# Output tail: three of the sixteen quads moved from a VectorE pass to ScalarE scaling plus an accumulating store

A Trainium2 kernel in raw Bass, reviewed for correctness before it was run.

## The reference

~~~python
import numpy as np
import jax
import jax.numpy as jnp
def _softmax(x, axis=-1):
    return jax.nn.softmax(x, axis=axis)
def _gelu(x):
    return jax.nn.gelu(x, approximate=True)
def _silu(x):
    return jax.nn.silu(x)
def _sigmoid(x):
    return jax.nn.sigmoid(x)
def _layernorm(x, axis=-1, eps=1e-05):
    m = jnp.mean(x, axis=axis, keepdims=True)
    v = jnp.var(x, axis=axis, keepdims=True)
    return (x - m) / jnp.sqrt(v + eps)
def _scatter_add(tgt, idx, src, axis=0):
    return tgt.at[idx].add(src)
def _segment_sum(src, seg, n):
    return jax.ops.segment_sum(src, seg, n)
kernel_name = 'mk_cond_resid_d2_seqx_r4_4a3a72'
def setup_inputs(seed: int=0):
    np.random.seed(seed)
    _w = jnp.asarray
    def _rec_inputs():
        import jax
        import jax.numpy as jnp
        _rk = jax.random.key(seed)
        x = -1.394e-06 + 0.9999 * jax.random.normal(jax.random.fold_in(_rk, 1), (32, 64, 512), jnp.float32)
        _lenS = 64 - jax.random.randint(jax.random.fold_in(_rk, 7), (32,), 0, max(1, 64 // 4) + 1, jnp.int32)
        _lenS2 = 64 - jax.random.randint(jax.random.fold_in(_rk, 8), (32,), 0, max(1, 64 // 4) + 1, jnp.int32)
        cond_2048 = -0.00499425 + 1.0058 * jax.random.normal(jax.random.fold_in(_rk, 11), (32, 512), jnp.float32)
        return (x, cond_2048)
    x, cond_2048 = _rec_inputs()
    def _L0_cond_setup():
        import jax, jax.numpy as jnp
        import numpy as np
        B, T, D = (16, 128, 512)
        key = jax.random.key(seed)
        k0, k1, k2, k3 = jax.random.split(key, 4)
        scale = 1.0 / np.sqrt(D)
        return {'initial_state': jax.random.normal(k0, (B, D), jnp.float32), 'inputs': jax.random.normal(k1, (B, T, D), jnp.float32), 'W_ih': jax.random.normal(k2, (D, 3 * D), jnp.float32) * scale, 'W_hh': jax.random.normal(k3, (D, 3 * D), jnp.float32) * scale, 'b_ih': jnp.zeros((3 * D,), jnp.float32), 'b_hh': jnp.zeros((3 * D,), jnp.float32)}
    _L0_cond_all = _L0_cond_setup()
    _L0_cond_in = {k: v for k, v in _L0_cond_all.items() if k in ('W_ih', 'W_hh', 'b_ih', 'b_hh')}
    del _L0_cond_all
    def _L1_cond_setup():
        import jax, jax.numpy as jnp
        import numpy as np
        NUM_BLOCKS = 8
        NUM_LAYERS = 4
        EPS = 1e-06
        key = jax.random.key(seed)
        ks = jax.random.split(key, 6)
        B, S, H = (4, 1024, 512)
        inputs = jax.random.normal(ks[0], (B, S, H), dtype=jnp.float32)
        query_vectors = jax.random.normal(ks[1], (NUM_LAYERS, H), dtype=jnp.float32) * 0.01
        lim = float(np.sqrt(6.0 / (H + H)))
        Wk = jax.random.uniform(ks[2], (H, H), minval=-lim, maxval=lim, dtype=jnp.float32)
        Wo = jax.random.uniform(ks[3], (H, H), minval=-lim, maxval=lim, dtype=jnp.float32)
        rms_weight = jnp.ones((H,), dtype=jnp.float32)
        ln_gamma = jnp.ones((H,), dtype=jnp.float32)
        ln_beta = jnp.zeros((H,), dtype=jnp.float32)
        return {'inputs': inputs, 'layer_idx': 1, 'rms_weight': rms_weight, 'query_vectors': query_vectors, 'Wk': Wk, 'Wo': Wo, 'ln_gamma': ln_gamma, 'ln_beta': ln_beta}
    _L1_cond_all = _L1_cond_setup()
    _L1_cond_in = {k: v for k, v in _L1_cond_all.items() if k in ('rms_weight', 'Wk', 'Wo', 'ln_gamma', 'ln_beta')}
    del _L1_cond_all
    return {'x': x, 'cond_2048': cond_2048, 'L0_cond_W_ih': _L0_cond_in['W_ih'], 'L0_cond_W_hh': _L0_cond_in['W_hh'], 'L0_cond_b_ih': _L0_cond_in['b_ih'], 'L0_cond_b_hh': _L0_cond_in['b_hh'], 'L1_cond_rms_weight': _L1_cond_in['rms_weight'], 'L1_cond_Wk': _L1_cond_in['Wk'], 'L1_cond_Wo': _L1_cond_in['Wo'], 'L1_cond_ln_gamma': _L1_cond_in['ln_gamma'], 'L1_cond_ln_beta': _L1_cond_in['ln_beta']}
def reference(x, cond_2048, L0_cond_W_ih, L0_cond_W_hh, L0_cond_b_ih, L0_cond_b_hh, L1_cond_rms_weight, L1_cond_Wk, L1_cond_Wo, L1_cond_ln_gamma, L1_cond_ln_beta):
    import jax
    import jax.numpy as jnp
    def _L0_cond_ref(initial_state, inputs, W_ih, W_hh, b_ih, b_hh):
        import jax, jax.numpy as jnp
        import numpy as np
        B, T, D = (16, 128, 512)
        def cell(h, x):
            gi = x @ W_ih + b_ih
            gh = h @ W_hh + b_hh
            i_r, i_z, i_n = jnp.split(gi, 3, axis=-1)
            h_r, h_z, h_n = jnp.split(gh, 3, axis=-1)
            r = jax.nn.sigmoid(i_r + h_r)
            z = jax.nn.sigmoid(i_z + h_z)
            n = jnp.tanh(i_n + r * h_n)
            h_new = (1.0 - z) * n + z * h
            return (h_new, h_new)
        xs = jnp.swapaxes(inputs, 0, 1)
        _, hs = jax.lax.scan(cell, initial_state, xs)
        return jnp.swapaxes(hs, 0, 1)
    def _L1_cond_ref(inputs, layer_idx, rms_weight, query_vectors, Wk, Wo, ln_gamma, ln_beta):
        import jax, jax.numpy as jnp
        import numpy as np
        NUM_BLOCKS = 8
        NUM_LAYERS = 4
        EPS = 1e-06
        B, S, H = inputs.shape
        block_size = max(1, S // NUM_BLOCKS)
        n_blocks = S // block_size
        block_repr = inputs.reshape(B, n_blocks, block_size, H).sum(axis=2)
        keys = jnp.einsum('bnh,kh->bnk', block_repr, Wk)
        rms = jnp.sqrt(jnp.mean(keys * keys, axis=-1, keepdims=True) + EPS)
        keys = keys / rms * rms_weight
        q = query_vectors[layer_idx]
        scores = jnp.einsum('bnh,h->bn', keys, q)
        attn = jax.nn.softmax(scores, axis=-1)
        attended = jnp.einsum('bn,bnh->bh', attn, block_repr)
        attended = jnp.broadcast_to(attended[:, None, :], (B, S, H))
        proj = jnp.einsum('bsh,kh->bsk', attended, Wo)
        x = inputs + proj
        mu = jnp.mean(x, axis=-1, keepdims=True)
        var = jnp.mean((x - mu) ** 2, axis=-1, keepdims=True)
        out = (x - mu) / jnp.sqrt(var + EPS) * ln_gamma + ln_beta
        return out
    x = x + _L0_cond_ref(cond_2048, x, L0_cond_W_ih, L0_cond_W_hh, L0_cond_b_ih, L0_cond_b_hh)
    x = x + _L1_cond_ref(x, 1, L1_cond_rms_weight, cond_2048, L1_cond_Wk, L1_cond_Wo, L1_cond_ln_gamma, L1_cond_ln_beta)
    return x
_drawn_inputs = setup_inputs
def setup_inputs(seed=0):
    import zlib
    import numpy as np
    out = dict(_drawn_inputs(seed))
    spreads = {'L0_cond_b_ih': (0.0, 0.1),
     'L0_cond_b_hh': (0.0, 0.1),
     'L1_cond_rms_weight': (1.0, 0.2),
     'L1_cond_ln_gamma': (1.0, 0.2),
     'L1_cond_ln_beta': (0.0, 0.1)}
    factors = {}
    for name, (base, spread) in spreads.items():
        noise = np.random.default_rng([zlib.crc32(name.encode()), seed]).standard_normal(out[name].shape)
        drawn = base * np.exp(spread * noise) if base else spread * noise
        out[name] = jnp.asarray(drawn.astype(out[name].dtype))
    for name, factor in factors.items():
        out[name] = (out[name] * factor).astype(out[name].dtype)
    return out
~~~

## The kernel before

This version passed the check below.

Parts that the change does not touch are left out, as marked.

~~~python
from contextlib import ExitStack
import concourse.bass as bass
from concourse import mybir
F32 = mybir.dt.float32
F32R = mybir.dt.float32r
ALU = mybir.AluOpType
ACT = mybir.ActivationFunctionType
AX = mybir.AxisListType
B, T, D = 32, 64, 512
P = 128
NJ = D // P
G3 = 3 * P
Q = P // B
NQ = T // Q
S = 8
NB = T // S
NI = NQ // Q
EPS = 1e-6
def gru_block_attention(nc, x_tok_d, x_t_d, cond_d, w_ih_d, w_hh_d, b_ih_d, b_hh_rz_d, bias_d, recs_d, rows_d, wk_t_d,
                        wo_t_d, out):
    ctx = ExitStack()
    with ctx:
        def sb(name, shape, dt=F32):
            return ctx.enter_context(nc.sbuf_tensor(name, shape, dt))
        def pb(name):
            return ctx.enter_context(nc.psum_tensor(name, [P, 512], F32))
        def sem(name):
            return ctx.enter_context(nc.semaphore(name))
# ... lines 29 to 34 left out
        x1t = sb("x1t", [P, NQ, NJ, P])
        gcx = sb("gcx", [P, NQ, D])
        xt_hi = sb("xt_hi", [P, NJ, P], F32R)
        xt_lo = sb("xt_lo", [P, NJ, P], F32R)
# ... lines 39 to 70 left out
        score_n = sb("score_n", [P, 2, NJ])
        end = w_hh[:].rearrange("p k n -> p (k n)")
        small, probs = end[:, 27 * P:27 * P + 17], end[:, 27 * P + 17:27 * P + 17 + NB - 1]
        last_key, top, share = small[:, 0:2], small[:, 2:4], small[:, 4:6]
        last_var, last_rms, neg_max, prob_sum, top_max, denom = (small[:, c:c + 1] for c in range(6, 12))
        cp_sums, cp_const, inv, inv_d = small[:, 12:14], small[:, 14:15], small[:, 15:16], small[:, 16:17]
        att_first, att_t, cp, cp_t, cp_sq, cp_beta = (end[:, c * P:(c + 1) * P] for c in range(6))
        gcp_own, gcp_all, cross_own, rstd_of, stats_trash = (end[:, c * P:(c + 4) * P] for c in range(6, 26, 4))
        cross, var, rstd, rstd_tok, s2c = (end[:, 26 * P + c * NQ:26 * P + (c + 1) * NQ] for c in range(5))
        keys_wq, b_of_tok, last_hs, last_part = b_in[:, 0:D], b_in[:, D:D + P], b_in[:, D + P:D + 2 * P], b_in[:, D + 2 * P:D + 3 * P]
        gmask = b_in[:, 2 * D:3 * D].rearrange("p (j u) -> p j u", j=NJ)
        w_stage = gcx[:, 0:12, :].rearrange("p q n -> p (q n)").rearrange("p (k n) -> p k n", k=NJ)
        bias_in_rec = gcx[:, 12:14, :].rearrange("p q n -> p (q n)")[:, 0:6 * P]
        bias_rec = bias_in_rec[:, 0:D]
        zeros, rms_tok = gcx[:, 14, 0:P], gcx[:, 15, :]
        b_hh_rz = gi[:, 0, 0:2 * D].rearrange("p (j n) -> p j n", j=NJ)
        gates_ps, keys_ps = pb("gates_ps"), pb("keys_ps")
        gi_ps = [pb("gi_ps0"), pb("gi_ps1")]
        small_ps, third_ps, fourth_ps = pb("small_ps"), pb("third_ps"), pb("fourth_ps")
        first_ps = [pb("first_ps"), keys_ps, third_ps, fourth_ps]
        out_ps = [first_ps[0], third_ps, small_ps, gi_ps[1], gates_ps, gi_ps[0]]
        cross_ps = [keys_ps, gi_ps[0], keys_ps]
        parts_i = [(0,), (1,), (2, 3)]
        w_ih_in = [sem(f"w_ih_in{k}") for k in range(NJ)]
        w_hh_in = [sem(f"w_hh_in{k}") for k in range(NJ)]
        bias_in, consts_in, wk_in, wo_in, h0_in, b_in_loaded, x_first_in = (
            sem("bias_in"), sem("consts_in"), sem("wk_in"), sem("wo_in"), sem("h0_in"), sem("b_in_loaded"),
            sem("x_first_in"))
        x_t_in, x_tok_in, h_tok_in = sem("x_t_in"), sem("x_tok_in"), sem("h_tok_in")
        gi_moved = [sem("gi_moved0"), sem("gi_moved1")]
        zeros_made, made = sem("zeros_made"), sem("made")
        warmed, pe_warmed, bias_summed, first_laid, first_seeded = (
            sem("warmed"), sem("pe_warmed"), sem("bias_summed"), sem("first_laid"), sem("first_seeded"))
        wq_ready, beta_turned, gmask_made, step_made = (
            sem("wq_ready"), sem("beta_turned"), sem("gmask_made"), sem("step_made"))
        w_hi_ready, w_lo_ready, b_in_ready = sem("w_hi_ready"), sem("w_lo_ready"), sem("b_in_ready")
        x_hi_ready, x_lo_ready = sem("x_hi_ready"), sem("x_lo_ready")
        gi_done, gi_tok_ready = sem("gi_done"), sem("gi_tok_ready")
        gates_ready, ht_ready, seeded = sem("gates_ready"), sem("ht_ready"), sem("seeded")
        n_pre_ready = [sem("n_pre_ready0"), sem("n_pre_ready1")]
        rz_ready, n_ready, rh_ready = sem("rz_ready"), sem("n_ready"), sem("rh_ready")
        terms_ready, h_ready = sem("terms_ready"), sem("h_ready")
        x1t_ready, part_ready, beta_added = sem("x1t_ready"), sem("part_ready"), sem("beta_added")
        x1_ready, mean_ready, s2_ready, gcx_ready = sem("x1_ready"), sem("mean_ready"), sem("s2_ready"), sem("gcx_ready")
        turned_ready, br_ready, br_saved = sem("turned_ready"), sem("br_ready"), sem("br_saved")
        pre_step = sem("pre_step")
# ... lines 117 to 120 left out
            sem("keys_ready"), sem("key_sq_ready"), sem("key_dot_ready"), sem("key_var_ready"), sem("key_rms_ready"))
        last_keys_ready, last_dot_ready, last_sq_ready, last_sums_ready, last_var_ready, last_rms_ready = (
            sem("last_keys_ready"), sem("last_dot_ready"), sem("last_sq_ready"), sem("last_sums_ready"),
            sem("last_var_ready"), sem("last_rms_ready"))
        score_ready, scores_ps_ready, max_ready, probs_ready = (
            sem("score_ready"), sem("scores_ps_ready"), sem("max_ready"), sem("probs_ready"))
        top_step, share_ready, denom_step = sem("top_step"), sem("share_ready"), sem("denom_step")
        att_step, att_t_ready, first_proj_ready, last_proj_ready = (
            sem("att_step"), sem("att_t_ready"), sem("first_proj_ready"), sem("last_proj_ready"))
        cp_step, cp_ready, cp_t_ready, gcp_ready = sem("cp_step"), sem("cp_ready"), sem("cp_t_ready"), sem("gcp_ready")
        cp_squared, cp_beta_ready, cp_summed, cp_const_ready, s2c_ready = (
            sem("cp_squared"), sem("cp_beta_ready"), sem("cp_summed"), sem("cp_const_ready"),
            sem("s2c_ready"))
        gcp_laid, gcp_kept, cross_laid, cross_step = (
            sem("gcp_laid"), sem("gcp_kept"), sem("cross_laid"), sem("cross_step"))
        var_ready, std_ready, rstd_ready, rstd_spread, rstd_laid, rstd_kept = (
            sem("var_ready"), sem("std_ready"), sem("rstd_ready"), sem("rstd_spread"), sem("rstd_laid"), sem("rstd_kept"))
        u_laid, out_ready, out_stored = sem("u_laid"), sem("out_ready"), sem("out_stored")
        def wait(eng, s, value):
            if not (isinstance(value, int) and value <= 0):
                eng.wait_ge(s, value)
        def chunk(w, k, j):
            return w[:, k, :].rearrange("p (g j u) -> p j g u", g=3, j=NJ)[:, j]
        def gi_cols(j):
            return slice(j * G3, (j + 1) * G3)
        def gates_bank(t):
            return first_ps[t] if isinstance(t, int) and t < Q else gates_ps
        def by_step(tile):
            return tile.rearrange("p (c t) -> p c t", t=Q)
        def x1t_of(quad):
            return x1t[:, quad] if isinstance(quad, int) else x1t[:, bass.ds(quad, 1)].rearrange("p o k c -> p (o k) c")
        def gcx_of(quad):
            return gcx[:, quad] if isinstance(quad, int) else gcx[:, bass.ds(quad, 1)].rearrange("p o n -> p (o n)")
        def column(tile, quad):
            return tile[:, quad:quad + 1] if isinstance(quad, int) else tile[:, bass.ds(quad, 1)]
        def spread_rstd(eng, part):
            owns = parts_i[part]
            cols, size = slice(owns[0] * Q, (owns[-1] + 1) * Q), len(owns)
            mask = tok_of_b[:].rearrange("p (b t) -> p b t", t=Q)[:, None].broadcast_to([P, size, B, Q])
            scale = rstd[:, cols].rearrange("p (i t) -> p i t", i=size)[:, :, None].broadcast_to([P, size, B, Q])
            eng.tensor_tensor(rstd_of[:, owns[0] * P:(owns[-1] + 1) * P].rearrange("p (i b t) -> p i b t", i=size, t=Q),
                              mask, scale, ALU.mult).then_inc(rstd_spread, 1)
        block = ctx.enter_context(nc.Block())
        @block.sync
        def _(sp):
            def move_gi(i, s):
                idx, pos = i * S + s + 5, s + 5
                q, j = i * 2 + pos // Q, pos % Q
                slot, tok = (pos // Q) % 2, pos % 2
                wait(sp, gi_tok_ready, idx + 1 - Q)
                if j == 0 and not (isinstance(q, int) and q < 3):
                    wait(sp, x1t_ready, q - 1)
                sp.dma_start(gi[j * B:(j + 1) * B, slot, :], gi_tok[:, tok, :]).then_inc(gi_moved[tok], 16)
            def load_x_t(quad):
# ... lines 175 to 185 left out
            def steps(i, first=False, last=False):
                if last:
                    sp.wait_ge(wq_ready, 2)
                for s in range(S):
                    if first and s == 3:
                        sp.dma_start(wo_t[:], wo_t_d.rearrange("(k p) n -> p k n", p=P)).then_inc(wo_in, 16)
                    if first and s == 7:
                        sp.dma_start(wk_t[:], wk_t_d.rearrange("(k p) n -> p k n", p=P)).then_inc(wk_in, 16)
                    if s % Q == 0 and not last:
                        load_x_t(i * 2 + s // Q + 2)
                    if s % Q == 2:
                        load_x_tok(i * 2 + s // Q)
                    if not (last and i * S + s + 5 >= T):
                        move_gi(i, s)
                    if s % Q == Q - 1 and not (last and s == S - 1):
                        for j in range(NJ):
                            move_h(i * 2 + s // Q, s // Q, j)
# ... lines 203 to 230 left out
                sp.dma_start(recs[j * B:(j + 1) * B].rearrange("p c u -> p (c u)"),
                             recs_d[j:j + 1, :].broadcast_to([B, 4 * P])).then_inc(consts_in, 16)
            sp.dma_start(tok_consts[:].rearrange("p c n -> p (c n)"), rows_d[None, 0:2 * D].broadcast_to([P, 2 * D])
                         ).then_inc(consts_in, 16)
            sp.dma_start(rms_tok, rows_d[None, 2 * D:].broadcast_to([P, D])).then_inc(consts_in, 16)
            move_gi(0, -1)
            sp.wait_ge(w_lo_ready, NJ)
            sp.wait_ge(gates_ready, 1)
            steps(0, first=True)
            with sp.Fori(1, NB - 1) as i:
                steps(i)
            steps(NB - 1, last=True)
            for j in range(NJ):
                if j == 0:
                    sp.wait_ge(h_ready, 3 * T)
                    sp.wait_ge(x1_ready, NQ - 1)
                sp.dma_start(h_tok[:, j * P:(j + 1) * P], hist[j * B:(j + 1) * B, Q:S, :]).then_inc(h_tok_in, 16)
            for quad in range(NQ):
                sp.wait_ge(out_ready, quad + 1)
                sp.dma_start(out[:, quad, :], gcx[:, quad, :]).then_inc(out_stored, 16)
            sp.wait_ge(out_stored, 16 * NQ)
        @block.gpsimd
        def _(pool):
            pool.memset(ident[:], 0.0).then_inc(made, 1)
            pool.memset(same_b[:], 0.0).then_inc(made, 1)
            pool.memset(tok_of_b[:], 0.0).then_inc(made, 1)
            pool.memset(own_n[:], 0.0).then_inc(made, 1)
            pool.memset(half[:], -0.5).then_inc(made, 1)
            pool.memset(key_ss[:], 0.0).then_inc(made, 1)
            pool.memset(key_dot[:], 0.0).then_inc(made, 1)
            pool.wait_ge(made, 7)
            pool.affine_select(out=ident[:], in_=ident[:], compare_op=ALU.not_equal, fill=1.0, base=0,
                               pattern=[[-1, P]], channel_multiplier=1).then_inc(made, 1)
            for g in range(NJ):
                rows = slice(g * B, (g + 1) * B)
                v = same_b[rows, :].rearrange("p (j b) -> p j b", j=NJ)
                w = tok_of_b[rows, :].rearrange("p (b t) -> p b t", t=Q)
                pool.wait_ge(made, 8 + 3 * g)
                pool.affine_select(out=v, in_=v, compare_op=ALU.not_equal, fill=1.0, base=0,
# ... lines 270 to 280 left out
            pool.wait_ge(made, 8 + 3 * NJ)
            pool.wait_ge(b_in_loaded, 32)
            for j in range(NJ):
                rz_cols = b_in[:, j * G3 + P:(j + 1) * G3]
                pool.tensor_tensor(rz_cols, rz_cols, b_hh_rz[:, j, :], ALU.add).then_inc(b_in_ready, 1)
            pool.wait_ge(b_in_ready, NJ)
            pool.wait_ge(consts_in, 16 * (NJ + 2))
            pool.tensor_tensor(wq, wq, rms_tok, ALU.mult).then_inc(wq_ready, 1)
            pool.tensor_tensor(wq_rec, wq_rec, rms_rec, ALU.mult).then_inc(wq_ready, 1)
            with pool.Fori(1, NB) as i:
                save_block(i - 1)
            pool.wait_ge(gi_tok_ready, T - Q)
            pool.tensor_tensor(gmask, gamma_rec[:, None, :].broadcast_to([P, NJ, P]),
                               own_n[:, :, None].broadcast_to([P, NJ, P]), ALU.mult).then_inc(gmask_made, 1)
            pool.wait_ge(key_var_ready, 1)
            pool.tensor_tensor(key_rms[:], key_ss[:], half[:, 0:2], ALU.pow).then_inc(key_rms_ready, 1)
            pool.wait_ge(last_var_ready, 1)
            pool.tensor_tensor(last_rms, last_var, half[:, 0:1], ALU.pow).then_inc(last_rms_ready, 1)
        @block.scalar
        def _(act):
            def split_x(quad):
                wait(act, x_t_in, quad * 16)
                wait(act, gi_done, (quad - 1) * Q)
                act.activation(xt_hi[:], x1t_of(quad), ACT.Copy).then_inc(x_hi_ready, 1)
            act.wait_ge(zeros_made, 1)
            act.activation(scalar_warm[:], zeros[:, 0:1], ACT.Sigmoid).then_inc(warmed, 1)
            for k in range(NJ):
                if k == NJ - 1:
                    act.wait_ge(pe_warmed, Q + 1)
                    split_x(1)
                act.wait_ge(w_ih_in[k], 16)
                act.activation(w_ih_hi[:, k, :], w_stage[:, k, :], ACT.Copy).then_inc(w_hi_ready, 1)
            act.wait_ge(first_seeded, Q)
            act.activation(bhh_n[:], bias_rec[:, 3 * P:], ACT.Copy)
            def seed_n():
                act.activation(gates_ps[:, 3 * P:], bhh_n[:], ACT.Copy).then_inc(seeded, 1)
            def seed_rz(i, s, t):
                if s % Q == 0:
                    for tok in range(2):
                        wait(act, gi_moved[tok], (i * 2 + s // Q) * 32)
                first = (s % Q) * G3
                act.activation(gates_ps[:, P:3 * P], gi[:, (s // Q) % 2, first + P:first + G3], ACT.Copy
                               ).then_inc(seeded, 1)
            def square_keys(group):
# ... lines 325 to 328 left out
            def token_stats(quad, trash=third_ps[:]):
                wait(act, x1_ready, quad + 1)
                act.activation(trash, gcx_of(quad), ACT.Copy, scale=-1.0 / D, accum_out=column(x_mean, quad)
                               ).then_inc(mean_ready, 1)
                wait(act, mean_ready, quad + 1)
                act.activation(trash, gcx_of(quad), ACT.Square, bias=column(x_mean, quad),
                               accum_out=column(s2_tok, quad)).then_inc(s2_ready, 1)
            def add_beta(quad):
                if isinstance(quad, int) and quad == NQ - 1:
                    act.wait_ge(pre_step, 1)
                else:
                    wait(act, part_ready, quad + 1)
                tile = x1t_of(quad)
# ... lines 342 to 345 left out
            def sum_wo(first):
                act.wait_ge(wo_in, 16)
                for k in (first, first + 1):
                    ins = act.activation(wo_t[:, k, :], wo_t[:, k, :], ACT.Copy, accum_out=wo_sum[:, k:k + 1])
                ins.then_inc(wo_summed, 1)
            def centre_wo(first):
                if first == 0:
                    act.wait_ge(wo_summed, 2)
                    act.activation(wo_sum[:], wo_sum[:], ACT.Copy, scale=-1.0 / D).then_inc(wo_summed, 1)
                act.wait_ge(wo_summed, 3)
                for k in (first, first + 1):
# ... lines 357 to 365 left out
            def step(i, s, peeled=False, last=False):
# ... lines 367 to 385 left out
                if last and s == 6:
                    square_keys(1)
                    act.wait_ge(key_sq_ready, 2)
                if s % Q == 2 and not (peeled and s < Q):
                    token_stats(quad)
                if s % Q == 3 and not (peeled and s < Q) and not (last and s == S - 1):
                    add_beta(quad)
                if last and s < 2:
# ... lines 394 to 396 left out
                if last and s == 4:
                    act.wait_ge(mask_laid, 1)
                    act.activation(b_of_tok, small_ps[:, 0:P], ACT.Copy).then_inc(mask_ready, 1)
                if last and s == 5:
                    add_beta(NQ - 2)
# ... lines 402 to 419 left out
            act.wait_ge(share_ready, 1)
            act.activation(denom, prob_sum, ACT.Identity, scale=share[:, 0:1], bias=share[:, 1:2]
                           ).then_inc(denom_step, 1)
            act.activation(scalar_warm[:], half[:, 0:1], ACT.Sqrt, scale=-1.0).then_inc(warmed, 1)
            act.wait_ge(cp_ready, 1)
            act.wait_ge(last_sq_ready, 1)
            act.wait_ge(denom_step, 2)
            act.activation(cp_sq, cp, ACT.Square, scale=inv, accum_out=cp_sums[:, 0:1]).then_inc(cp_squared, 1)
            token_stats(NQ - 1, stats_trash)
            def root(part):
                owns = parts_i[part]
                cols = slice(owns[0] * Q, (owns[-1] + 1) * Q)
                act.wait_ge(var_ready, part + 1)
                act.activation(rstd[:, cols], var[:, cols], ACT.Sqrt).then_inc(std_ready, 1)
            def keep_rstd(part):
                owns = parts_i[part]
                act.wait_ge(rstd_laid, part + 1)
                act.activation(rstd_tok[:, owns[0] * Q:(owns[-1] + 1) * Q],
                               fourth_ps[:, P + owns[0] * Q:P + (owns[-1] + 1) * Q], ACT.Copy).then_inc(rstd_kept, 1)
            root(0)
            act.wait_ge(gcp_laid, 1)
            act.activation(gcp_all, gates_ps[:], ACT.Copy, scale=inv).then_inc(gcp_kept, 1)
            keep_rstd(0)
            root(1)
            act.wait_ge(s2_laid, 2)
            move_s2(NQ - Q, Q, fourth_ps, 4 * Q)
            keep_rstd(1)
            root(2)
            keep_rstd(2)
        @block.tensor
        def _(pe):
            def gi_chunk(idx, pos, quad, lo_last=False):
                tok, j = pos % 2, pos % Q
                if j == 0:
                    wait(pe, x_lo_ready, quad)
                wait(pe, gi_tok_ready, idx - 1 - Q)
                terms = ((xt_hi, w_ih_hi), (xt_hi, w_ih_lo), (xt_lo, w_ih_hi))
                order = [(k, a, w) for k in range(NJ) for a, w in terms]
                if lo_last:
                    order = [(k, a, w) for a, w in (terms[0], terms[2], terms[1]) for k in range(NJ)]
                for m, (k, a, w) in enumerate(order):
                    if lo_last and w is w_ih_lo:
                        pe.wait_ge(w_lo_ready, k + 1)
                    mm = pe.matmul(gi_ps[tok][:, 0:G3], a[:, k, :], w[:, k, gi_cols(j)], start=(m == 0),
                                   stop=(m == 3 * NJ - 1))
                mm.then_inc(gi_done, 1)
            def keys(group, part):
                if part == 0:
# ... lines 468 to 476 left out
            def step(i, s, first=False, last=False):
                t = i * S + s
                if not (isinstance(t, int) and t < Q):
                    wait(pe, seeded, t * 2 + 2 - 2 * Q)
                before = turned[:, (s - 1) % S, :]
# ... lines 482 to 489 left out
                mm.then_inc(gates_ready, 1)
                if not (last and t + 5 >= T):
                    gi_chunk(t + 5, s + 5, i * 2 + (s + 5) // Q)
                if last and 3 <= s < S - 1:
# ... lines 494 to 508 left out
            def keep_warm(times):
                for _ in range(times):
                    mm = pe.matmul(gates_ps[:], xt_hi[:, 0, :], xt_hi[:], start=True, stop=True)
                return mm
            keep_warm(7).then_inc(pe_warmed, 1)
            pe.wait_ge(x_first_in, 16)
# ... lines 515 to 520 left out
                        mm = pe.matmul(first_ps[t][j * B:(j + 1) * B, 0:G3], x1t[:, 0, k, t::Q],
                                       w_stage[:, k, gi_cols(j)], start=False, stop=False, skip_group_check=True)
                    if k == 1:
                        mm.then_inc(first_laid, 1)
            pe.wait_ge(made, 8 + 3 * NJ)
            pe.wait_ge(w_hi_ready, NJ)
            gi_chunk(Q, Q, 1, lo_last=True)
            for s in range(S):
                step(0, s, first=True)
            with pe.Fori(1, NB - 1) as i:
                for s in range(S):
                    step(i, s)
            for s in range(S):
                step(NB - 1, s, last=True)
            def lay_x1(quad):
                bank = out_ps[quad % len(out_ps)]
                if quad == NQ - 1:
                    pe.wait_ge(x1t_ready, NQ)
                if quad >= len(out_ps):
                    pe.wait_ge(out_ready, quad - len(out_ps) + 1)
                elif bank is gates_ps:
                    pe.wait_ge(gcp_kept, 1)
                elif bank is cross_ps[1]:
                    pe.wait_ge(cross_step, 4)
                v = bank[:].rearrange("p (j k u) -> p k j u", j=NJ, k=NJ)
                for k in range(NJ):
                    pe.matmul(v[:, k], x1t[:, quad, k, :], ident[:], is_transpose=True, start=(k == 0), stop=False,
                              skip_group_check=True)
            def recurrence_layout(dst, stationary, w):
                for k in range(NJ):
                    for j in range(NJ):
                        mm = pe.matmul(dst[j * B:(j + 1) * B, 0:P], stationary[:, k * B:(k + 1) * B],
                                       w[:, k, j * P:(j + 1) * P], start=(k == 0), stop=(k == NJ - 1))
                return mm
            pe.wait_ge(score_ready, 1)
            pe.matmul(fourth_ps[:, 0:NB], same_b[:], score_n[:].rearrange("p h n -> p (h n)"),
                      start=True, stop=True).then_inc(scores_ps_ready, 1)
            pe.wait_ge(s2_moved, 1)
# ... lines 559 to 591 left out
            def add_gcp(i, gs=range(Q)):
                pe.wait_ge(gcp_kept, 1)
                for g in gs:
                    rows = slice(g * B, (g + 1) * B)
                    pe.matmul(out_ps[(i * Q + g) % len(out_ps)][:], rstd_of[rows, i * P:(i + 1) * P],
                              gcp_all[rows, :], start=False, stop=True, skip_group_check=True,
                              tile_position=(g * B, 0)).then_inc(u_laid, 1)
            pe.wait_ge(cp_t_ready, 1)
            cross_sums(0, 0)
# ... lines 601 to 611 left out
            pe.wait_ge(s2_split, 2)
            pe.wait_ge(rstd_kept, 1)
            lay_s2(NQ - Q, Q, fourth_ps, 4 * Q)
            lay_x1(4)
# ... lines 616 to 624 left out
            lay_x1(9)
            pe.wait_ge(rstd_kept, 2)
            lay_rstd(2)
            lay_x1(10)
# ... lines 629 to 635 left out
        def _(dve):
# ... lines 637 to 639 left out
            def keep_gi(idx, pos):
# ... lines 641 to 643 left out
                dve.tensor_tensor(gi_tok[:, tok, :], gi_ps[tok][:, 0:G3], b_in[:, gi_cols(j)],
                                  ALU.add).then_inc(gi_tok_ready, 1)
            parts = (slice(0, B), slice(B, 2 * B), slice(2 * B, P))
            first, rest = parts[0], slice(B, P)
# ... lines 648 to 659 left out
            def add_turned(quad, slot):
                wait(dve, ht_ready, quad * (3 * Q) + 3 * Q + 3)
                tile = x1t_of(quad).rearrange("p k (b t) -> p (k b) t", t=Q)
                dve.tensor_tensor(tile, tile, turned[:, slot * Q:(slot + 1) * Q, :].rearrange("p t c -> p c t"),
                                  ALU.add).then_inc(x1t_ready, 1)
            def sum_steps(quad, slot):
                dve.tensor_reduce(parts_t[:, slot, :], x1t_of(quad).rearrange("p k (b t) -> p (k b) t", t=Q), AX.X,
                                  ALU.add).then_inc(part_ready, 1)
            def add_tokens(quad):
                wait(dve, x_tok_in, (quad + 1) * 16)
                wait(dve, h_tok_in, (quad + 1) * (16 * NJ))
                dve.tensor_tensor(gcx_of(quad), gcx_of(quad), h_tok[:], ALU.add).then_inc(x1_ready, 1)
            def centre_tokens(quad):
                wait(dve, s2_ready, quad + 1)
                dve.scalar_tensor_tensor(out=gcx_of(quad), in0=gcx_of(quad), scalar=column(x_mean, quad),
                                         in1=gamma_tok, op0=ALU.add, op1=ALU.mult).then_inc(gcx_ready, 1)
            def block_sum(nb):
                wait(dve, part_ready, nb * 2 + 2)
                wait(dve, br_saved, nb)
                dve.tensor_tensor(br_turned[:], parts_t[:, 0, :], parts_t[:, 1, :], ALU.add).then_inc(turned_ready, 1)
                wait(dve, turned_ready, nb + 1)
                dve.transpose(br_cur[:], br_turned[:]).then_inc(br_ready, 1)
            def keys_dot(group):
# ... lines 683 to 686 left out
                dve.tensor_tensor_reduce(keys_wq[rows, :], gi_ps[group][rows, :], wq[rows, :], 1.0, 0.0, ALU.mult,
                                         ALU.add, key_dot[rows, group:group + 1]).then_inc(key_dot_ready, 1)
            def score_keys():
                dve.wait_ge(key_rms_ready, 1)
# ... lines 691 to 695 left out
            def step(i, s, peeled=False, last=False):
# ... lines 697 to 708 left out
                for number, c in enumerate((first, rest)):
                    dve.tensor_tensor(n[:, c], r[:, c], i_n[:, c], ALU.add).then_inc(n_pre_ready[number], 1)
                dve.tensor_tensor(zh[:, rest], z[:, rest], before[:, rest], ALU.mult).then_inc(terms_ready, 1)
                if last and s == S - 1:
# ... lines 713 to 761 left out
                if last and s == 4:
                    dve.tensor_reduce(last_part, x1t[:, NQ - 1].rearrange("p k (b t) -> p (k b) t", t=Q), AX.X,
                                      ALU.add).then_inc(pre_step, 1)
                    split_s2(0, NQ - Q)
                if last and s == 5:
                    keys_dot(0)
                    dve.wait_ge(pre_step, 1)
                    dve.wait_ge(part_ready, NQ - 1)
                    dve.tensor_tensor(last_part, last_part, parts_t[:, 0, :], ALU.add).then_inc(pre_step, 1)
                if last and s == 6:
                    dve.wait_ge(ht_ready, 3 * T)
# ... lines 773 to 778 left out
                    dve.wait_ge(pre_step, 3)
                    dve.tensor_tensor(last_part, last_part, last_hs, ALU.add).then_inc(pre_step, 1)
            def split_s2(first, end_):
                dve.wait_ge(step_made, 1)
# ... lines 783 to 798 left out
            for t in range(Q):
                dve.wait_ge(first_laid, t + 1)
                dve.tensor_tensor(first_ps[t][:], first_ps[t][:], bias_rec, ALU.add).then_inc(first_seeded, 1)
            split_w(1)
            split_x(1)
# ... lines 804 to 817 left out
            dve.wait_ge(br_saved, NB - 1)
            dve.tensor_tensor(br_turned[:], last_part, turned[:, S - 1, :], ALU.add).then_inc(turned_ready, 1)
            dve.tensor_scalar(top[:, 0:1], neg_max, -1.0, None, ALU.mult).then_inc(top_step, 1)
            def att_block(nb):
                dve.wait_ge(att_step, nb)
                dve.scalar_tensor_tensor(out=att_first, in0=br_all[:, nb * P:(nb + 1) * P], scalar=probs[:, nb:nb + 1],
                                         in1=att_first, op0=ALU.mult, op1=ALU.add).then_inc(att_step, 1)
            dve.wait_ge(probs_ready, 1)
            dve.tensor_scalar(att_first, br_all[:, 0:P], probs[:, 0:1], None, ALU.mult).then_inc(att_step, 1)
# ... lines 827 to 851 left out
            dve.scalar_tensor_tensor(out=cp, in0=gi_ps[0][:, 0:P], scalar=share[:, 0:1], in1=cp,
                                     op0=ALU.mult, op1=ALU.add).then_inc(cp_ready, 1)
            dve.wait_ge(cp_ready, 1)
            dve.transpose(cp_t, cp).then_inc(cp_t_ready, 1)
# ... lines 856 to 867 left out
            def cross_own_sums(part):
                owns = parts_i[part]
                cols = slice(owns[0] * Q, (owns[-1] + 1) * Q)
                size = len(owns)
                own = cross_own[:, 0:size * P]
                dve.wait_ge(cross_laid, part + 1)
# ... lines 874 to 879 left out
                dve.tensor_reduce(cross[:, cols].rearrange("p (i t) -> p i t", i=size),
                                  own.rearrange("p (i b t) -> p i t b", i=size, t=Q), AX.X, ALU.add
                                  ).then_inc(cross_step, 1)
            def cross_part(part):
# ... lines 884 to 886 left out
                dve.scalar_tensor_tensor(out=var[:, cols], in0=cross[:, cols], scalar=inv_d, in1=s2c[:, cols],
                                         op0=ALU.mult, op1=ALU.add).then_inc(var_ready, 1)
            def inverse(part):
                owns = parts_i[part]
# ... lines 891 to 893 left out
                dve.wait_ge(rstd_ready, part + 1)
            def finish(quad):
                dve.wait_ge(gcx_ready, quad + 1)
                dve.wait_ge(u_laid, quad + 1)
                dve.wait_ge(rstd_kept, (1, 2, 3, 3)[quad // Q])
                dve.scalar_tensor_tensor(out=gcx[:, quad, :], in0=gcx[:, quad, :], scalar=rstd_tok[:, quad:quad + 1],
                                         in1=out_ps[quad % len(out_ps)][:], op0=ALU.mult, op1=ALU.add
                                         ).then_inc(out_ready, 1)
            add_tokens(NQ - 1)
            cross_own_sums(0)
            dve.wait_ge(cp_summed, 1)
            dve.tensor_reduce(cp_const, fourth_ps[:, 0:2], AX.X, ALU.add).then_inc(cp_step, 1)
            dve.wait_ge(cp_step, 2)
            dve.wait_ge(denom_step, 3)
            dve.tensor_scalar(cp_const, cp_const, 1.0 / D, EPS, ALU.mult, ALU.add).then_inc(cp_const_ready, 1)
            add_const(0, NQ - Q)
            cross_part(0)
            split_s2(NQ - Q, NQ)
            inverse(0)
            spread_rstd(dve, 0)
            cross_own_sums(1)
            cross_part(1)
            inverse(1)
            spread_rstd(dve, 1)
            finish(0)
            dve.wait_ge(beta_added, NQ)
            add_turned(NQ - 1, 1)
            finish(1)
            finish(2)
            dve.wait_ge(s2_moved, 2)
            add_const(NQ - Q, NQ)
            cross_own_sums(2)
            cross_part(2)
            finish(3)
            inverse(2)
            spread_rstd(dve, 2)
            for quad in range(Q, 2 * Q):
                finish(quad)
            centre_tokens(NQ - 1)
            for quad in range(2 * Q, NQ):
                finish(quad)
def kernel(**inputs):
    import numpy as _np
    import concourse.bacc as _bacc
    from concourse import mybir as _mybir
    from concourse.bass_utils import run_bass_kernel_spmd as _run
    nc = _bacc.Bacc("TRN2", target_bir_lowering=False, num_devices=1)
    x, cond = inputs["x"], inputs["cond_2048"]
    def by_chunk(a, gates):
        return a.reshape(-1, 3, NJ, P)[:, list(gates)].transpose(0, 2, 1, 3)
    b_hh = by_chunk(inputs["L0_cond_b_hh"], (0, 1, 2))[0]
    b_ih = by_chunk(inputs["L0_cond_b_ih"], (2, 0, 1)).reshape(NJ, G3)
    rms, gamma, beta = (inputs[f"L1_cond_{name}"] for name in ("rms_weight", "ln_gamma", "ln_beta"))
    laid_out = {
        "x_tok": x.reshape(B, NQ, Q, D).transpose(0, 2, 1, 3).reshape(P, NQ, D),
        "x_t": x.reshape(B, NQ, Q, NJ, NJ, B).transpose(3, 5, 1, 4, 0, 2).reshape(P, NQ * NJ, P),
        "cond": cond.reshape(B, NJ, P).transpose(1, 0, 2).reshape(P, P),
        "w_ih": by_chunk(inputs["L0_cond_W_ih"], (2, 0, 1)).reshape(D, 3 * D), "w_hh": inputs["L0_cond_W_hh"],
        "b_ih": b_ih,
# ... lines 953 to 962 left out
    for name, a in laid_out.items():
        a = _np.ascontiguousarray(a)
        arrays[f"in_{name}_dram"] = a
        args.append(nc.dram_tensor(f"in_{name}_dram", a.shape, _mybir.dt.from_np(a.dtype), kind="ExternalInput").ap())
    args.append(nc.dram_tensor("out_dram", (P, NQ, D), F32, kind="ExternalOutput").ap())
    gru_block_attention(nc, *args)
    r = _run(nc, [arrays], core_ids=[0])
    got = r.results[0]["out_dram"].reshape(B, Q, NQ, D)
    return _np.ascontiguousarray(got.transpose(0, 2, 1, 3)).reshape(B, T, D)
~~~

## The change

The last phase is bound by VectorE, which finishes every quad with one `scalar_tensor_tensor` over SBUF and PSUM. For quads 5, 7 and 10, ScalarE now scales `gcx` by `rstd_tok` and copies the PSUM bank into a free part of the old `w_hh` space. SP stores the scaled half and a GpSimd DMA with `accum_op=ALU.add` adds the copied half onto it in DRAM. The bank and store waits are renumbered, so `out_ready` counts only the quads that VectorE still finishes.

~~~diff
--- before.py
+++ after.py
@@ -90,8 +90,10 @@
         first_ps = [pb("first_ps"), keys_ps, third_ps, fourth_ps]
         out_ps = [first_ps[0], third_ps, small_ps, gi_ps[1], gates_ps, gi_ps[0]]
         cross_ps = [keys_ps, gi_ps[0], keys_ps]
         parts_i = [(0,), (1,), (2, 3)]
+        added_quads = (5, 7, 10)
+        laid_kept = [end[:, (28 + 4 * m) * P:(32 + 4 * m) * P] for m in range(len(added_quads))]
         w_ih_in = [sem(f"w_ih_in{k}") for k in range(NJ)]
         w_hh_in = [sem(f"w_hh_in{k}") for k in range(NJ)]
         bias_in, consts_in, wk_in, wo_in, h0_in, b_in_loaded, x_first_in = (
             sem("bias_in"), sem("consts_in"), sem("wk_in"), sem("wo_in"), sem("h0_in"), sem("b_in_loaded"),
@@ -135,8 +137,10 @@
             sem("gcp_laid"), sem("gcp_kept"), sem("cross_laid"), sem("cross_step"))
         var_ready, std_ready, rstd_ready, rstd_spread, rstd_laid, rstd_kept = (
             sem("var_ready"), sem("std_ready"), sem("rstd_ready"), sem("rstd_spread"), sem("rstd_laid"), sem("rstd_kept"))
         u_laid, out_ready, out_stored = sem("u_laid"), sem("out_ready"), sem("out_stored")
+        scaled_ready, laid_copied, scaled_stored, laid_stored = (
+            sem("scaled_ready"), sem("laid_copied"), sem("scaled_stored"), sem("laid_stored"))
         def wait(eng, s, value):
             if not (isinstance(value, int) and value <= 0):
                 eng.wait_ge(s, value)
         def chunk(w, k, j):
@@ -152,8 +156,12 @@
         def gcx_of(quad):
             return gcx[:, quad] if isinstance(quad, int) else gcx[:, bass.ds(quad, 1)].rearrange("p o n -> p (o n)")
         def column(tile, quad):
             return tile[:, quad:quad + 1] if isinstance(quad, int) else tile[:, bass.ds(quad, 1)]
+        def dve_outs(quad):
+            return quad + 1 - added_outs(quad)
+        def added_outs(quad):
+            return sum(q <= quad for q in added_quads)
         def spread_rstd(eng, part):
             owns = parts_i[part]
             cols, size = slice(owns[0] * Q, (owns[-1] + 1) * Q), len(owns)
             mask = tok_of_b[:].rearrange("p (b t) -> p b t", t=Q)[:, None].broadcast_to([P, size, B, Q])
@@ -245,11 +253,17 @@
                     sp.wait_ge(h_ready, 3 * T)
                     sp.wait_ge(x1_ready, NQ - 1)
                 sp.dma_start(h_tok[:, j * P:(j + 1) * P], hist[j * B:(j + 1) * B, Q:S, :]).then_inc(h_tok_in, 16)
             for quad in range(NQ):
-                sp.wait_ge(out_ready, quad + 1)
-                sp.dma_start(out[:, quad, :], gcx[:, quad, :]).then_inc(out_stored, 16)
-            sp.wait_ge(out_stored, 16 * NQ)
+                if quad in added_quads:
+                    sp.wait_ge(scaled_ready, added_outs(quad))
+                    sp.dma_start(out[:, quad, :], gcx[:, quad, :]).then_inc(scaled_stored, 16)
+                else:
+                    sp.wait_ge(out_ready, dve_outs(quad))
+                    sp.dma_start(out[:, quad, :], gcx[:, quad, :]).then_inc(out_stored, 16)
+            sp.wait_ge(out_stored, 16 * (NQ - len(added_quads)))
+            sp.wait_ge(scaled_stored, 16 * len(added_quads))
+            sp.wait_ge(laid_stored, 16 * len(added_quads))
         @block.gpsimd
         def _(pool):
             pool.memset(ident[:], 0.0).then_inc(made, 1)
             pool.memset(same_b[:], 0.0).then_inc(made, 1)
@@ -295,8 +309,12 @@
             pool.wait_ge(key_var_ready, 1)
             pool.tensor_tensor(key_rms[:], key_ss[:], half[:, 0:2], ALU.pow).then_inc(key_rms_ready, 1)
             pool.wait_ge(last_var_ready, 1)
             pool.tensor_tensor(last_rms, last_var, half[:, 0:1], ALU.pow).then_inc(last_rms_ready, 1)
+            for m, quad in enumerate(added_quads):
+                pool.wait_ge(laid_copied, m + 1)
+                pool.wait_ge(scaled_stored, 16 * (m + 1))
+                pool.dma_start(out[:, quad, :], laid_kept[m], accum_op=ALU.add).then_inc(laid_stored, 16)
         @block.scalar
         def _(act):
             def split_x(quad):
                 wait(act, x_t_in, quad * 16)
@@ -444,9 +462,20 @@
             act.wait_ge(s2_laid, 2)
             move_s2(NQ - Q, Q, fourth_ps, 4 * Q)
             keep_rstd(1)
             root(2)
+            def scale_and_copy(quad):
+                m = added_quads.index(quad)
+                act.wait_ge(gcx_ready, quad + 1)
+                act.wait_ge(rstd_kept, (1, 2, 3, 3)[quad // Q])
+                act.activation(gcx[:, quad, :], gcx[:, quad, :], ACT.Copy, scale=rstd_tok[:, quad:quad + 1]
+                               ).then_inc(scaled_ready, 1)
+                act.wait_ge(u_laid, quad + 1)
+                act.activation(laid_kept[m], out_ps[quad % len(out_ps)][:], ACT.Copy).then_inc(laid_copied, 1)
+            scale_and_copy(added_quads[0])
+            scale_and_copy(added_quads[1])
             keep_rstd(2)
+            scale_and_copy(added_quads[2])
         @block.tensor
         def _(pe):
             def gi_chunk(idx, pos, quad, lo_last=False):
                 tok, j = pos % 2, pos % Q
@@ -535,10 +564,12 @@
             def lay_x1(quad):
                 bank = out_ps[quad % len(out_ps)]
                 if quad == NQ - 1:
                     pe.wait_ge(x1t_ready, NQ)
-                if quad >= len(out_ps):
-                    pe.wait_ge(out_ready, quad - len(out_ps) + 1)
+                if quad - len(out_ps) in added_quads:
+                    pe.wait_ge(laid_copied, added_outs(quad - len(out_ps)))
+                elif quad >= len(out_ps):
+                    pe.wait_ge(out_ready, dve_outs(quad - len(out_ps)))
                 elif bank is gates_ps:
                     pe.wait_ge(gcp_kept, 1)
                 elif bank is cross_ps[1]:
                     pe.wait_ge(cross_step, 4)
@@ -927,12 +958,14 @@
             finish(3)
             inverse(2)
             spread_rstd(dve, 2)
             for quad in range(Q, 2 * Q):
-                finish(quad)
+                if quad not in added_quads:
+                    finish(quad)
             centre_tokens(NQ - 1)
             for quad in range(2 * Q, NQ):
-                finish(quad)
+                if quad not in added_quads:
+                    finish(quad)
 def kernel(**inputs):
     import numpy as _np
     import concourse.bacc as _bacc
     from concourse import mybir as _mybir
~~~

## The check

The check is the build for the chip, then a run in the instruction-level simulator with its race detector on. The run must end, and the outputs must be finite and agree with the reference within bounds. The ways it can end:

A. it passes
B. a data race: two accesses to the same memory (SBUF, PSUM or DRAM) that nothing orders, a PSUM bank conflict among them
C. a semaphore race: a wait that different increments can meet, or an increment or clear that is not ordered with a wait and can change what the wait sees
D. deadlock or hang: instructions wait on each other for ever, whether the build finds the cycle, the simulator stops, or the run times out
E. NaN or inf turns up in an output or on the way
F. wrong values: finite, but they differ from the reference by more than the check allows
G. a read of memory that was never written or still holds another tile's data, or an access out of bounds
H. the build refuses the kernel: no space, an operand or instruction that the hardware rules do not allow, or a check of the builder such as low-precision accumulation
I. the chip stops the program with an error

## The review, before the run

**Renumbered counts.** VectorE now finishes 0, 1, 2, 3, 4, 6, 8, 9, 11 to 15, which is 13 increments of `out_ready`. `dve_outs(6)` is 6, `dve_outs(8)` is 7, `dve_outs(9)` is 8 and `dve_outs(15)` is 13, so each matches. The final `out_stored` wait is 16 × 13, also right. No stale `out_ready` count appears in the lines shown.

**PSUM reuse.** Quad 5 uses `gi_ps[0]`, quad 7 `third_ps` and quad 10 `gates_ps`. ScalarE reads each after `u_laid` reaches `quad + 1`. The next PE writers are quads 11 and 13, which wait for `laid_copied` 1 and 2. Quad 10's bank has no successor, since quad 16 does not exist. Safe.

**SBUF space.** If `w_hh` is `[P, NJ, 3D]`, as its use suggests, `end` has 48·P columns. The new tiles take 28P to 40P. The named views stop below 28P, with `small` and `probs` at 27P to 27P+24. Old `w_hh` readers are PE matmuls that precede the awaited `u_laid`. Safe.

**`gcx` in place.** ScalarE waits `gcx_ready` at `quad + 1` and `rstd_kept` at 2 or 3. SP reads after `scaled_ready`, which ScalarE alone raises, in order. Safe.

**Deadlock.** `keep_rstd(2)` now follows `scale_and_copy(7)`, which needs `u_laid` 8. That needs PE to lay quads 6 and 7, hence `finish(0)` and `finish(1)`, which come before anything needing `rstd_kept` 3. `lay_x1(10)` needs `finish(4)`, which needs only `rstd_kept` 2. No cycle is visible.

**Operands and numerics.** `ACT.Copy` with a `[P, 1]` scale is already used for `gcp_all`. The accumulating DMA is issued from GpSimd, the queue that the Trainium skill's page "DMA: Bandwidth & Descriptors" requires for it. Splitting multiply and add changes at most rounding.

**DRAM order, the doubtful place.** `out[:, quad, :]` is written by an SP store and then read and rewritten by the accumulate. The only order between them is `pool.wait_ge(scaled_stored, 16 * (m + 1))`. All three SP stores raise this one semaphore by 16 each.

SP issues the quad 5 store after `scaled_ready` 1, the quad 6 store after `out_ready` 6, and the quad 7 store after `scaled_ready` 2. It never waits on `scaled_stored` between them. ScalarE does not wait for any store either: after `laid_copied` for quad 5 it goes straight to scaling quad 7. So the stores of quads 5 and 7, and in principle 10, may be in flight together.

For m = 0 the wait value is 16. It can be met by quad 5's increments, by quad 7's, or by a mix of both, such as 9 and 7. The accumulate on quad 5 could then start while its base store is still landing. For m = 1 the value 32 can likewise be met without quad 7's store. Only m = 2, at 48, waits for the total.

Issue order on SP does not close this. The same page says that completion is not FIFO per issuing engine, and that two in-flight DMAs on one semaphore can fill each other's counts.

The older code avoids the pattern where the lines are visible. `w_ih_in` and `w_hh_in` have one semaphore per load, `gi_moved` has one per `gi_tok` slot, `x_first_in` is separate from `x_t_in`, and `out_stored` is awaited only at its total. `scaled_stored` breaks that habit with partial waits. `laid_stored` is awaited only at its total and is fine.

The likely result is a report on the semaphore itself. A checker that treats the edge as absent could instead report the DRAM overlap. Simulated values may well be right, because the first store would normally land first. One semaphore per added quad would close it.

Least trusted: the `scaled_stored` wait in the GpSimd loop.

Chances: A 14%, B 9%, C 67%, D 3%, E 1%, F 2%, G 1%, H 2%, I 1%.

Forecast: C

## The result

The version failed with a semaphore race.

~~~text
SemaphoreRace: Pool (I-381) waits for semaphore $212 scaled_stored >= 16, which can be met by SP (I-262) (incremented it to 16) and also by SP (I-266) (incremented it to 32): on hardware the wait may pass after either.
~~~

## The repair

A later version passed the same check. Against the failing version:

~~~diff
--- before.py
+++ after.py
@@ -132,20 +132,20 @@
         cp_step, cp_ready, cp_t_ready, gcp_ready = sem("cp_step"), sem("cp_ready"), sem("cp_t_ready"), sem("gcp_ready")
         cp_squared, cp_beta_ready, cp_summed, cp_const_ready, s2c_ready = (
             sem("cp_squared"), sem("cp_beta_ready"), sem("cp_summed"), sem("cp_const_ready"),
             sem("s2c_ready"))
         gcp_laid, gcp_kept, cross_laid, cross_step = (
             sem("gcp_laid"), sem("gcp_kept"), sem("cross_laid"), sem("cross_step"))
         var_ready, std_ready, rstd_ready, rstd_spread, rstd_laid, rstd_kept = (
             sem("var_ready"), sem("std_ready"), sem("rstd_ready"), sem("rstd_spread"), sem("rstd_laid"), sem("rstd_kept"))
         u_laid, out_ready, out_stored = sem("u_laid"), sem("out_ready"), sem("out_stored")
-        scaled_ready, laid_copied, scaled_stored, laid_stored = (
-            sem("scaled_ready"), sem("laid_copied"), sem("scaled_stored"), sem("laid_stored"))
+        scaled_ready, laid_copied, laid_stored = sem("scaled_ready"), sem("laid_copied"), sem("laid_stored")
+        scaled_stored = [sem(f"scaled_stored{m}") for m in range(len(added_quads))]
         def wait(eng, s, value):
             if not (isinstance(value, int) and value <= 0):
                 eng.wait_ge(s, value)
         def chunk(w, k, j):
             return w[:, k, :].rearrange("p (g j u) -> p j g u", g=3, j=NJ)[:, j]
         def gi_cols(j):
             return slice(j * G3, (j + 1) * G3)
         def gates_bank(t):
             return first_ps[t] if isinstance(t, int) and t < Q else gates_ps
@@ -250,24 +250,26 @@
             steps(NB - 1, last=True)
             for j in range(NJ):
                 if j == 0:
                     sp.wait_ge(h_ready, 3 * T)
                     sp.wait_ge(x1_ready, NQ - 1)
                 sp.dma_start(h_tok[:, j * P:(j + 1) * P], hist[j * B:(j + 1) * B, Q:S, :]).then_inc(h_tok_in, 16)
             for quad in range(NQ):
                 if quad in added_quads:
                     sp.wait_ge(scaled_ready, added_outs(quad))
-                    sp.dma_start(out[:, quad, :], gcx[:, quad, :]).then_inc(scaled_stored, 16)
+                    sp.dma_start(out[:, quad, :], gcx[:, quad, :]
+                                 ).then_inc(scaled_stored[added_outs(quad) - 1], 16)
                 else:
                     sp.wait_ge(out_ready, dve_outs(quad))
                     sp.dma_start(out[:, quad, :], gcx[:, quad, :]).then_inc(out_stored, 16)
             sp.wait_ge(out_stored, 16 * (NQ - len(added_quads)))
-            sp.wait_ge(scaled_stored, 16 * len(added_quads))
+            for stored in scaled_stored:
+                sp.wait_ge(stored, 16)
             sp.wait_ge(laid_stored, 16 * len(added_quads))
         @block.gpsimd
         def _(pool):
             pool.memset(ident[:], 0.0).then_inc(made, 1)
             pool.memset(same_b[:], 0.0).then_inc(made, 1)
             pool.memset(tok_of_b[:], 0.0).then_inc(made, 1)
             pool.memset(own_n[:], 0.0).then_inc(made, 1)
             pool.memset(half[:], -0.5).then_inc(made, 1)
             pool.memset(key_ss[:], 0.0).then_inc(made, 1)
@@ -306,19 +308,19 @@
             pool.wait_ge(gi_tok_ready, T - Q)
             pool.tensor_tensor(gmask, gamma_rec[:, None, :].broadcast_to([P, NJ, P]),
                                own_n[:, :, None].broadcast_to([P, NJ, P]), ALU.mult).then_inc(gmask_made, 1)
             pool.wait_ge(key_var_ready, 1)
             pool.tensor_tensor(key_rms[:], key_ss[:], half[:, 0:2], ALU.pow).then_inc(key_rms_ready, 1)
             pool.wait_ge(last_var_ready, 1)
             pool.tensor_tensor(last_rms, last_var, half[:, 0:1], ALU.pow).then_inc(last_rms_ready, 1)
             for m, quad in enumerate(added_quads):
                 pool.wait_ge(laid_copied, m + 1)
-                pool.wait_ge(scaled_stored, 16 * (m + 1))
+                pool.wait_ge(scaled_stored[m], 16)
                 pool.dma_start(out[:, quad, :], laid_kept[m], accum_op=ALU.add).then_inc(laid_stored, 16)
         @block.scalar
         def _(act):
             def split_x(quad):
                 wait(act, x_t_in, quad * 16)
                 wait(act, gi_done, (quad - 1) * Q)
                 act.activation(xt_hi[:], x1t_of(quad), ACT.Copy).then_inc(x_hi_ready, 1)
             act.wait_ge(zeros_made, 1)
             act.activation(scalar_warm[:], zeros[:, 0:1], ACT.Sigmoid).then_inc(warmed, 1)
~~~

## Why

**The fault.** SP stores three quads and raises one semaphore for all of them:

`sp.dma_start(out[:, quad, :], gcx[:, quad, :]).then_inc(scaled_stored, 16)`

GpSimd then waits on that semaphore at values below its final total:

`pool.wait_ge(scaled_stored, 16 * (m + 1))`

The waits are for 16, 32 and 48. Each is meant to say that the store of one particular quad, 5, 7 or 10, has landed. The semaphore only adds up, so it cannot say whose increments it holds.

**What orders the stores.** After the store of quad 5, SP waits for `out_ready` 6, stores quad 6, waits for `scaled_ready` 2 and stores quad 7. None of these waits looks at `scaled_stored`.

ScalarE raises `scaled_ready` to 2 after it has scaled quad 7. On the way it waits for `gcx_ready`, `rstd_kept` and `u_laid`, none of which a store raises. GpSimd's wait and its accumulating DMA also hold nothing back: `laid_stored` is awaited only by SP, after its last store.

So no chain runs from GpSimd's first wait, or from the landing of quad 5, to the issue of quad 7's store. Both stores can be in flight while GpSimd waits for 16. Sixteen increments may come from quad 5 alone or partly from each.

**The message.** It names a wait for `scaled_stored >= 16` on Pool, which is the case m = 0. Its two candidates raise the count to 16 and to 32, so they are the first and second stores on this semaphore: quads 5 and 7.

Their numbers, I-262 and I-266, fit this if each wait and each DMA takes one number. Then quad 5's DMA is 262, quad 6's wait and DMA are 263 and 264, and quad 7's are 265 and 266.

The same reasoning applies to the wait for 32, which quad 10's store could help to meet. Only the wait for 48 equals the sum of all increments and has one meaning.

**The repair.** Three lines work together:

- `scaled_stored = [sem(f"scaled_stored{m}") for m in range(len(added_quads))]` gives each store its own semaphore.
- `.then_inc(scaled_stored[added_outs(quad) - 1], 16)` picks index 0, 1 or 2 for quads 5, 7 and 10.
- `pool.wait_ge(scaled_stored[m], 16)` waits for the full count of that one store.

Each semaphore now has a single DMA behind it, and 16 is all that the DMA will ever add. This is a cure: the accumulate on quad 5 now starts only after quad 5's own store is complete.

The loop `for stored in scaled_stored:` at the end of SP only follows from the new form. The old final wait, for 48, was not ambiguous. The declaration of `scaled_ready`, `laid_copied` and `laid_stored` only loses the name that moved out. The counting through `dve_outs` and `added_outs`, the PSUM waits and the new `end` slices are untouched, and they pass with the repaired version.

**What stays open.** The failing run printed one report, so it does not show whether the wait for 32 would have been reported, nor whether the simulated values were right. Having SP wait for each scaled store to land before issuing the next would be another way to order the increments; not run.

## On a chip

Yes, it could do harm. The Trainium skill's page "DMA: Bandwidth & Descriptors" says that completions on one issuing engine are not FIFO, that two in-flight DMAs sharing a semaphore can satisfy a wait early (seen on trn2 as stale partitions), and that an accumulate reads its destination and writes it later, with nothing holding the bytes in between. Parts of quad 5 or 7 could then lose one of the two halves of the sum; how often that would happen in this kernel is not shown.

## The review in hindsight

The forecast was right, in both cause and letter. The deciding step was to follow SP from one scaled store to the next and find that "It never waits on `scaled_stored` between them", then to check that ScalarE does not wait for a store either. With both stores possibly in flight, "16" has two sources, and the message names that same wait.

One supporting argument is loose. The review says that `scaled_stored` "breaks that habit with partial waits". The visible older code has partial waits on shared semaphores too: `wait(act, x_t_in, quad * 16)` and `wait(dve, x_tok_in, (quad + 1) * 16)`, in a version that passed. A partial wait is therefore not the fault by itself. What matters is whether anything holds the next transfer back until the awaited one has landed or the waiter has passed, and the review's trace of SP and ScalarE did establish that nothing does for `scaled_stored`.

The remark that the simulated values "may well be right" was not tested by any run shown.

## What to carry to other kernels

When several DMAs raise one semaphore and a consumer waits for less than the total, find the chain that keeps the next DMA from being issued until the awaited ones have landed or that wait has passed. Being issued in order from one engine is not such a chain. If there is none, give each transfer its own semaphore and wait for its full 16; a wait for the sum of all increments may stay shared. Check this above all when a new consumer starts to wait on single stores that nothing else paces.
